# A change to a kernel

A Trainium2 kernel in raw Bass. Each change is traced through the code before it is run; then its result is given, and at the end why.

## The inputs

From the reference program:

~~~python
kernel_name = 'mk_early_fusion_embed_d1_tok_img768_r4_34a771'
~~~

The reference program's inputs, by name, type and shape:

~~~text
x: float32 [8, 3, 518, 518]
x_txt: int32 [8, 32]
L0_tok_conv_w: float32 [192, 3, 16, 16]
L0_tok_conv_b: float32 [192]
L0_tok_pos_table: float32 [1024, 192]
L0_txt_weight: float32 [192, 50257]
L0_attn_W_attn: float32 [192, 576]
L0_attn_b_attn: float32 [576]
L0_attn_P_q: float32 [192, 96]
L0_attn_P_k: float32 [192, 96]
L0_attn_P_v: float32 [192, 96]
L0_attn_W_back: float32 [96, 192]
L0_attn_W_proj: float32 [192, 192]
L0_attn_b_proj: float32 [192]
L0_ffn_w1: float32 [768, 192]
L0_ffn_g1: float32 [192]
L0_ffn_w2: float32 [192, 768]
L0_ffn_g2: float32 [768]
~~~

## The kernel

This version passes the check below. Parts that the changes do not touch are left out, as marked.

~~~python
from contextlib import ExitStack
import concourse.bass as bass
from concourse import mybir
F32 = mybir.dt.float32
BF16 = mybir.dt.bfloat16
I32 = mybir.dt.int32
ALU = mybir.AluOpType
ACT = mybir.ActivationFunctionType
AX_X = mybir.AxisListType.X
P = 128
B, C_IN, IMG, PATCH = 8, 3, 518, 16
SIDE = IMG // PATCH
NPATCH = SIDE * SIDE
NTXT = 32
S = NPATCH + NTXT
D, DC, H = 192, 96, 12
HD = DC // H
DH = D // 2
DFF = 768
KC = C_IN * PATCH * PATCH
KT = KC // P
NT = NPATCH // P
NTT = NT + 1
GRP = 4
W = GRP * P
HALVES = NT // GRP
NGRP = B * HALVES
TXT_TILES = B * NTXT // P
NPART = 6
KROWS = NPART * HD
MROW = 64
KALL = MROW + 3
VW = HD + 1
TOK = B * S
CT = TOK // P
FT = DFF // P
UPW = DFF // 2
NEG = -1.0e30
MAGIC = 1.5 * 2.0 ** 23
LN_EPS, RMS_EPS, Q_EPS = 1e-5, 1e-6, 1e-5
PARTS_Q = (0, 1, 2, 0, 1, 0)
PARTS_K = (0, 0, 0, 1, 1, 2)
def s2_chunks(j):
    left = S - P * j
    n = -(-left // 512)
    w = -(-left // (n * 32)) * 32
    return [(c * w, min(w, left - c * w)) for c in range(n)]
CHUNKS = [(j, a, w) for j in range(NTT) for a, w in s2_chunks(j)]
NS2 = len(CHUNKS)
DONE_AT = [max(n for n, c in enumerate(CHUNKS) if c[0] == j) + 1 for j in range(NTT)]
POFF = [sum(S - P * i for i in range(j)) for j in range(NTT)]
PCOLS = POFF[NT] + NTXT
S1_USES = [(i, 0, P * (i + 1)) for i in range(NT)] + [(NT, 0, NPATCH), (NT, NPATCH, NTXT)]
NS1 = len(S1_USES) + 2
RING2, RING3 = 2, 3
CONSTANTS = 7
NSETUP = 14
SUM_STEPS = 9 + NT + 2
WEIGHT_STEPS = SUM_STEPS + 16
FIRST, SECOND = 11, 9
NORM = 6
def early_fusion_kernel(nc, xT, idx, conv_w, conv_b, pos, emb, w_attn, p_q, p_k, p_v, w_back, w_proj, b_proj,
                        w1, g1, w2, g2, out):
    q_dram = nc.dram_tensor("q_stacked", (B, DC, NPART, S), BF16, kind="Internal").ap()
    k_dram = nc.dram_tensor("k_stacked", (B, DC, NPART, S), BF16, kind="Internal").ap()
    v_dram = nc.dram_tensor("v_tiles", (B, H, P, NTT, VW), F32, kind="Internal").ap()
    h_dram = nc.dram_tensor("embedded", (B, S, D), F32, kind="Internal").ap()
    h2_dram = nc.dram_tensor("attended", (TOK, D), F32, kind="Internal").ap()
    with ExitStack() as ctx:
        def sb(name, shape, dt=F32):
            return ctx.enter_context(nc.sbuf_tensor(name, shape, dt))
        def sem(name):
            return ctx.enter_context(nc.semaphore(name))
        psum = ctx.enter_context(nc.psum_tensor("psum", [P, 8, 512], F32))
        identf = sb("identf", [P, P])
        ident = sb("ident", [P, P], BF16)
        tri = sb("tri", [P, P], BF16)
        ones = sb("ones", [P, P])
# ... lines 79 to 84 left out
        wat = sb("wat", [DH, 6, D + 1])
        pqkv = sb("pqkv", [DH, 6, DC])
        wqkv = sb("wqkv", [DH + 1, 2, 3, DC])
        wbt = sb("wbt", [DH, 2, DC])
        wpj = sb("wpj", [DH, 2, D])
        wout = sb("wout", [DC + 1, D])
        w1f = sb("w1f", [DH, 2, DFF])
        w2f = sb("w2f", [P, FT, D])
        w1q = sb("w1q", [DH, 2, DFF], BF16)
# ... lines 94 to 107 left out
        zT = sb("zT", [DH + 1, 2, W])
        split = sb("split", [DC, 2, 3, W], BF16)
        rest = sb("rest", [DC, 2, W])
        vA = sb("vA", [P, H, GRP, VW])
        qs = sb("qs", [P, RING2, S], BF16)
        ks = sb("ks", [P, RING2, S], BF16)
        vs = sb("vs", [P, RING2, NTT, VW])
        pT = sb("pT", [P, RING2, PCOLS])
        nmax = sb("nmax", [P, NTT + 1])
        nmrest = sb("nmrest", [P, NTT])
        nmparts = sb("nmparts", [P, NTT, 3], BF16)
        rden = sb("rden", [P, NTT])
        cx = sb("cx", [P, NTT, DC])
        cxT = sb("cxT", [DC + 1, RING3, P])
        hB = sb("hB", [P, NTT, D])
        h2B = sb("h2B", [P, RING3, D])
        hC = sb("hC", [P, RING3, D])
# ... lines 125 to 139 left out
        setup_loaded = sem("setup_loaded")
        const_step = sem("const_step")
        weights_step = sem("weights_step")
# ... lines 143 to 154 left out
        qkv_loaded = [sem("qkv_loaded0"), sem("qkv_loaded1")]
        hB_loaded = sem("hB_loaded")
        s1_done, s1_read = sem("s1_done"), sem("s1_read")
        parts_step, parts_ready = sem("parts_step"), sem("parts_ready")
        s2_done, exp_done = sem("s2_done"), sem("exp_done")
        av_done, rden_ready, av_read = sem("av_done"), sem("rden_ready"), sem("av_read")
        cxT_done, cxT_copied = sem("cxT_done"), sem("cxT_copied")
        proj_done, h2_ready = sem("proj_done"), sem("h2_ready")
        h2_stored = [sem(f"h2_stored{i}") for i in range(RING3)]
        hC_loaded = [sem(f"hC_loaded{i}") for i in range(RING3)]
# ... lines 165 to 173 left out
        def own_wait(eng):
            eng.sem_inc(waits_met, 1)
# ... lines 176 to 185 left out
        def stage_b(eng, before, head_step, after):
            with eng.Fori(0, B) as b:
                before(b)
                with eng.Fori(0, H // 2 - 1) as pair:
                    for par in range(RING2):
                        head_step(b, pair, par, True)
                head_step(b, H // 2 - 1, 0, True)
                head_step(b, H // 2 - 1, 1, False)
                after(b)
# ... lines 195 to 197 left out
        vP = psum[:, 6, 0:GRP * DC].rearrange("p (t c) -> p t c", t=GRP)
        s1P = [psum[:, 2 * i:2 * i + 2, :].rearrange("p a b -> p (a b)") for i in range(RING2)]
        s2P = [psum[:, 4 + i, :] for i in range(RING3)]
        avP = psum[:, 7, 0:NTT * VW].rearrange("p (t c) -> p t c", t=NTT)
        cxTP = [psum[0:DC, 4 + i, 0:P] for i in range(RING3)]
        projP = [psum[:, i, 0:D] for i in range(RING3)]
        x1TP = psum[0:DH, 0, 0:P].bitcast(BF16).rearrange("p (a t) -> p a t", a=2)
        upP = psum[:, 1:3, 0:UPW]
        x2TP = psum[:, 3, 0:FT * P // 2].bitcast(BF16).rearrange("p (f t) -> p f t", f=FT)
        downP = psum[:, 4, 0:D]
        foldP = [psum[0:DH + 1, a, 0:3 * DC].rearrange("p (m c) -> p m c", m=3) for a in range(2)]
        woutP = psum[0:DC, 2, 0:D]
        wsumP = psum[:, 3, 0:2]
        @block.sync
        def _(sp):
            sp.dma_start(idx_sb[:], idx).then_inc(idx_loaded, 16)
            sp.dma_start(wat[:], w_attn).then_inc(setup_loaded, 16)
            sp.dma_start(pqkv[:, 0:2, :], p_q).then_inc(setup_loaded, 16)
            sp.dma_start(pqkv[:, 2:4, :], p_k).then_inc(setup_loaded, 16)
# ... lines 217 to 219 left out
            sp.dma_start(posb[:], pos).then_inc(setup_loaded, 16)
            sp.dma_start(convb[:], conv_b.partition_broadcast(P)).then_inc(setup_loaded, 16)
            sp.dma_start(g1b[:], g1.partition_broadcast(P)).then_inc(setup_loaded, 16)
            sp.dma_start(g2b[:], g2.partition_broadcast(P)).then_inc(setup_loaded, 16)
            sp.dma_start(wbt[:], w_back).then_inc(setup_loaded, 16)
            sp.dma_start(wpj[:], w_proj).then_inc(setup_loaded, 16)
            sp.dma_start(wout[DC:DC + 1, :], b_proj).then_inc(setup_loaded, 16)
            sp.dma_start(w1f[:], w1).then_inc(setup_loaded, 16)
            sp.dma_start(w2f[:], w2).then_inc(setup_loaded, 16)
            sp.dma_start(xt[:, 1], xT[1]).then_inc(x_loaded[1], 16)
            def store_group(g, b, half, tiles):
# ... lines 231 to 263 left out
            def batch_stores(b, prefetch):
                for half in range(HALVES):
                    g = b * HALVES + half
                    if prefetch:
                        sp.wait_ge(conv_done, g * GRP + GRP)
                        sp.dma_start(xt[:, half], xT[bass.ds(g + RING2, 1)].rearrange("a p k t -> (a p) k t")
                                     ).then_inc(x_loaded[half], 16)
                    store_group(g, b, half, GRP)
# ... lines 272 to 279 left out
            with sp.Fori(0, B) as b:
                sp.wait_ge(h2_ready, b * NTT + RING3)
                sp.dma_start(hB[:, 0:NT, :], h_dram[bass.ds(b, 1), 0:NPATCH, :].rearrange("a (t p) d -> (a p) t d", p=P)
                             ).then_inc(hB_loaded, 16)
                sp.dma_start(hB[0:NTXT, NT, :], h_dram[bass.ds(b, 1), NPATCH:S, :].rearrange("a t d -> (a t) d")
                             ).then_inc(hB_loaded, 16)
                with sp.Fori(0, H // 2) as pair:
                    for par in range(2):
                        head = pair * 2 + par
                        sp.wait_ge(av_done, b * H + head + 1)
                        sp.dma_start(qs[0:KROWS, par, :],
                                     q_dram[bass.ds(b, 1), bass.ds(head * HD, HD)].rearrange("a r s t -> (a r s) t")
                                     ).then_inc(qkv_loaded[par], 16)
                        sp.dma_start(ks[0:KROWS, par, :],
                                     k_dram[bass.ds(b, 1), bass.ds(head * HD, HD)].rearrange("a r s t -> (a r s) t")
                                     ).then_inc(qkv_loaded[par], 16)
                        sp.dma_start(vs[:, par, 0:NT, :],
                                     v_dram[bass.ds(b, 1), bass.ds(head, 1), :, 0:NT, :]
                                     .rearrange("a h p t c -> (a h p) t c")).then_inc(qkv_loaded[par], 16)
                        sp.dma_start(vs[0:NTXT, par, NT, :],
                                     v_dram[bass.ds(b, 1), bass.ds(head, 1), 0:NTXT, NT, :]
                                     .rearrange("a h p c -> (a h p) c")).then_inc(qkv_loaded[par], 16)
                for t in range(NTT):
                    rows = P if t < NT else NTXT
                    sp.wait_ge(h2_ready, b * NTT + t + 1 + RING3)
                    sp.dma_start(h2_dram[bass.ds(b * S + t * P, rows), :],
                                 h2B[0:rows, t % RING3, :]).then_inc(h2_stored[t % RING3], 16)
            for k in range(RING3):
                sp.wait_ge(h2_stored[k], 16 * (1 + B * NTT // RING3))
            def load_tile(row, k):
                sp.dma_start(hC[:, k, :], h2_dram[row, :]).then_inc(hC_loaded[k], 16)
# ... lines 311 to 325 left out
        def _(pool):
            for s, n in ((h_ready, RING2), (h_stored[0], 16), (h_stored[1], 16), (zT_done, 1), (zT_copied, 2), (v_done, 1),
                         (rest_ready, 2), (v_copied, 1), (qk_stored, 16 * 2 * NPART), (v_stored, 16),
                         (av_done, RING2), (s1_read, RING2), (exp_done, RING3), (av_read, 1), (cxT_done, 1),
                         (cxT_copied, RING3), (proj_done, RING3), (h2_ready, RING3), *((q, 16) for q in h2_stored),
                         *((q, 16) for q in out_stored), (x1T_done, 1), (x1T_copied, 1), (gelu_done, 1), (x2T_done, 1),
                         (x2T_copied, 1), (second_step, SECOND)):
                pool.sem_inc(s, n)
# ... lines 334 to 362 left out
                def link(m, ins):
                    ins.then_inc(norm_step, 1)
                    pool.wait_ge(norm_step, t * NORM + m)
# ... lines 366 to 387 left out
        def _(act):
            def group_a(g, tiles):
                cols = tiles * P
                act.wait_ge(zT_done, g + 2)
                act.wait_ge(v_done, g + 1)
                for a in range(2):
                    nc.scalar.copy(zT[0:DH, a, 0:cols], zTP[a][:, 0:cols]).then_inc(zT_copied, 1)
                act.wait_ge(qk_stored, g * (16 * 2 * NPART) + 16 * 2 * NPART)
                for which in range(2):
                    act.wait_ge(qk_done, g * 2 + which + 1)
                    nc.scalar.copy(split[:, which, 0, 0:cols], qkP[which][:, 0:cols]).then_inc(hi_ready, 1)
                act.wait_ge(v_done, g + 2)
                act.wait_ge(v_stored, g * 16 + 16)
                for t in range(tiles):
                    last = nc.scalar.copy(vA[:, :, t, 0:HD], vP[:, t, :].rearrange("p (h c) -> p h c", h=H))
                last.then_inc(v_copied, 1)
            act.wait_ge(weights_step, WEIGHT_STEPS)
            with act.Fori(0, NGRP) as g:
                group_a(g, GRP)
            group_a(NGRP, TXT_TILES)
            def exps(b, pair, par, following):
                seq = b * H + pair * 2 + par
                act.wait_ge(av_done, seq + 1)
                for n, (j, a, w) in enumerate(CHUNKS):
                    rows = P if j < NT else NTXT
                    act.wait_ge(s2_done, seq * NS2 + n + 1)
                    nc.scalar.activation(pT[0:rows, par, POFF[j] + a:POFF[j] + a + w], s2P[n % RING3][0:rows, 0:w],
                                         ACT.Exp).then_inc(exp_done, 1)
            def context_out(b):
                for t in range(NTT):
                    n = b * NTT + t
                    rows = P if t < NT else NTXT
                    act.wait_ge(cxT_done, n + 2)
                    act.wait_ge(proj_done, n + 1)
                    nc.scalar.copy(cxT[0:DC, t % RING3, 0:rows], cxTP[t % RING3][:, 0:rows]).then_inc(cxT_copied, 1)
            stage_b(act, lambda b: None, exps, context_out)
            def up_first(t, k, lap):
                act.wait_ge(x1T_done, t + 2)
                nc.scalar.copy(x1T[:], x1TP).then_inc(x1T_copied, 1)
                act.wait_ge(up_done, t + 1)
                act.wait_ge(first_step, t * FIRST + FIRST)
                nc.scalar.activation(gl[:, k, :].rearrange("p (a f) -> p a f", a=2), upP, ACT.Gelu,
                                     scale=stC[:, k, 13:14]).then_inc(gelu_done, 1)
            def down_second(t, k, lap):
                act.wait_ge(x2T_done, t + 2)
                nc.scalar.copy(x2T[:], x2TP).then_inc(x2T_copied, 1)
            stage_c(act, up_first, down_second)
        @block.vector
        def _(dve):
            count = [0]
            def link(ins):
                count[0] += 1
                ins.then_inc(weights_step, 1)
                dve.wait_ge(weights_step, count[0])
            for ap, value in ((ones[:], 1.0), (zT[DH:DH + 1, 1, :], 1.0), (vA[:, :, :, HD], 1.0), (cxT[DC:DC + 1], 1.0),
                              (qs[32:MROW], 0.0), (qs[MROW:96], 0.0), (ks[32:MROW], 0.0), (ks[MROW:96], 1.0),
                              (nmax[:], 0.0)):
                link(nc.vector.memset(ap, value))
            dve.wait_ge(setup_loaded, 16 * NSETUP)
            for t in range(NT):
                link(nc.vector.tensor_tensor(posb[:, t, :], posb[:, t, :], convb[:], ALU.add))
# ... lines 449 to 455 left out
                factor = HD ** -0.5 if m == 0 else 1.0
                for a in range(2):
                    link(nc.vector.tensor_scalar(wqkv[0:DH + a, a, m, :], foldP[a][0:DH + a, m, :], factor, None, ALU.mult))
            link(nc.vector.tensor_copy(wout[0:DC, :], woutP))
            link(nc.vector.tensor_scalar(wscale[:], wsumP, 1.0 / (D * DFF), Q_EPS, ALU.mult, ALU.max))
            link(nc.vector.reciprocal(winv[:], wscale[:]))
            link(nc.vector.tensor_scalar(wdq[:], wscale[:], 1.0 / 127.0, None, ALU.mult))
# ... lines 463 to 510 left out
            def maxima(seq):
                for u, (i, k0, w) in enumerate(S1_USES):
                    rows = P if i < NT else NTXT
                    col = i + (k0 > 0)
                    dve.wait_ge(s1_done, seq * NS1 + u + 1)
                    nc.vector.tensor_reduce(nmax[0:rows, col:col + 1], s1P[u % RING2][0:rows, 0:w], AX_X, ALU.max,
                                            negate=True).then_inc(s1_read, 1)
                dve.wait_ge(s1_read, seq * NS1 + len(S1_USES) + RING2)
                nc.vector.tensor_tensor(nmax[0:NTXT, NT:NTT], nmax[0:NTXT, NT:NTT], nmax[0:NTXT, NTT:NTT + 1], ALU.min
                                        ).then_inc(parts_step, 1)
                dve.wait_ge(parts_step, seq * 4 + 1)
                nc.vector.tensor_copy(nmparts[:, :, 0], nmax[:, 0:NTT]).then_inc(parts_step, 1)
                dve.wait_ge(parts_step, seq * 4 + 2)
                nc.vector.tensor_tensor(nmrest[:], nmax[:, 0:NTT], nmparts[:, :, 0], ALU.subtract).then_inc(parts_step, 1)
                dve.wait_ge(parts_step, seq * 4 + 3)
                nc.vector.tensor_copy(nmparts[:, :, 1], nmrest[:]).then_inc(parts_step, 1)
                dve.wait_ge(parts_step, seq * 4 + 4)
                nc.vector.tensor_tensor(nmparts[:, :, 2], nmrest[:], nmparts[:, :, 1], ALU.subtract
                                        ).then_inc(parts_ready, 1)
            def maxima_in(seq, par):
                dve.wait_ge(s1_done, seq * NS1 + NS1 - 1)
                nc.vector.tensor_copy(qs[MROW:KALL, par, 0:NPATCH], s1P[0][MROW:KALL, :]).then_inc(s1_read, 1)
                dve.wait_ge(s1_done, seq * NS1 + NS1)
                nc.vector.tensor_copy(qs[MROW:KALL, par, NPATCH:S], s1P[1][MROW:KALL, 0:NTXT]).then_inc(s1_read, 1)
            def head_step(b, pair, par, following):
                seq = b * H + pair * 2 + par
                if following:
                    maxima(seq + 1)
                av = avP
                dve.wait_ge(av_done, seq + 1 + RING2)
                nc.vector.reciprocal(rden[:, 0:NT], av[:, 0:NT, HD]).then_inc(rden_ready, 1)
                nc.vector.reciprocal(rden[0:NTXT, NT:NTT], av[0:NTXT, NT:NTT, HD]).then_inc(rden_ready, 1)
                dve.wait_ge(cxT_done, b * NTT + 1)
                dve.wait_ge(rden_ready, seq * 2 + 2)
                col = bass.ds((pair * 2 + par) * HD, HD)
                nc.vector.tensor_tensor(cx[:, 0:NT, col], av[:, 0:NT, 0:HD],
                                        rden[:, 0:NT].unsqueeze(2).to_broadcast([P, NT, HD]), ALU.mult)
                nc.vector.tensor_tensor(cx[0:NTXT, NT, col], av[0:NTXT, NT, 0:HD],
                                        rden[0:NTXT, NT:NTT].to_broadcast([NTXT, HD]), ALU.mult).then_inc(av_read, 1)
                if following:
                    maxima_in(seq + 1, 1 - par)
            def first_maxima(b):
                maxima(b * H)
                maxima_in(b * H, 0)
            def residual(b):
                dve.wait_ge(hB_loaded, b * 32 + 32)
                for t in range(NTT):
                    n = b * NTT + t
                    rows = P if t < NT else NTXT
                    dve.wait_ge(proj_done, n + 1 + RING3)
                    dve.wait_ge(h2_stored[t % RING3], (b * (NTT // RING3) + t // RING3) * 16 + 16)
                    nc.vector.tensor_tensor(h2B[0:rows, t % RING3, :], projP[t % RING3][0:rows], hB[0:rows, t, :], ALU.add
                                            ).then_inc(h2_ready, 1)
            stage_b(dve, first_maxima, head_step, residual)
            def quant_first(t, k, lap):
                s, h = stC[:, k, :], hC[:, k, :]
                base = t * FIRST
                def link(m, ins):
                    ins.then_inc(first_step, 1)
                    dve.wait_ge(first_step, base + m)
# ... lines 571 to 590 left out
                def link(m, ins):
                    ins.then_inc(second_step, 1)
                    dve.wait_ge(second_step, base + m)
# ... lines 594 to 613 left out
        def _(pe):
# ... lines 615 to 628 left out
            def group_a(g, half, lap, tiles):
                n0 = g * GRP
                if half is not None:
                    pe.wait_ge(x_loaded[half], lap * 16 + 16)
                    for t in range(tiles):
                        pe.wait_ge(h_ready, n0 + t + 1)
                        for k in range(KT):
                            last = mm(convP[t % RING2], xt[:, half, k, t * P:t * P + P], convw[:, k, :],
                                      start=k == 0, stop=k == KT - 1)
                        last.then_inc(conv_done, 1)
                pe.wait_ge(zT_copied, g * 2 + 2)
                for t in range(tiles):
                    pe.wait_ge(z_ready, n0 + t + 1)
                    for a in range(2):
                        last = nc.tensor.transpose(zTP[a][:, t * P:t * P + P], zA[:, t, a * DH:a * DH + DH], identf[:])
                last.then_inc(zT_done, 1)
                cols = tiles * P
                pe.wait_ge(zT_copied, g * 2 + 4)
                for which in range(2):
                    pe.wait_ge(rest_ready, g * 2 + which + 1)
                    for a in range(2):
                        last = mm(qkP[which][:, 0:cols], wqkv[0:DH + a, a, which, :], zT[0:DH + a, a, 0:cols],
                                  start=a == 0, stop=a == 1)
                    last.then_inc(qk_done, 1)
                pe.wait_ge(v_copied, g + 1)
                for t in range(tiles):
                    for a in range(2):
                        last = mm(vP[:, t, :], zT[0:DH + a, a, t * P:t * P + P], wqkv[0:DH + a, a, 2, :],
                                  start=a == 0, stop=a == 1)
                last.then_inc(v_done, 1)
# ... lines 659 to 662 left out
            def row_scores(seq, par, u):
                i, k0, w = S1_USES[u]
                rows = P if i < NT else NTXT
                place = s1P[u % RING2]
                pe.wait_ge(s1_read, seq * NS1 + u + 1)
                if rows < P:
                    own_wait(pe)
                diag = P * i - k0 if i < NT or k0 else None
                for c in range(0, w, 512):
                    cw = min(512, w - c)
                    last = mm(place[0:rows, c:c + cw], qs[0:KROWS, par, P * i:P * i + rows],
                              ks[0:KROWS, par, k0 + c:k0 + c + cw], start=True, stop=True, skip_group_check=True)
                    if diag is not None and c <= diag < c + cw:
                        last = mm(place[0:rows, diag:diag + rows], tri[0:rows, 0:rows], ident[0:rows, 0:rows],
                                  start=False, stop=True, skip_group_check=True)
                last.then_inc(s1_done, 1)
            def maxima_as_rows(seq):
                pe.wait_ge(parts_ready, seq + 1)
                pe.wait_ge(s1_read, seq * NS1 + NS1 - 1)
                for t in range(NT):
                    last = mm(s1P[0][MROW:KALL, P * t:P * t + P], nmparts[:, t, :], ident[:], start=True, stop=True)
                last.then_inc(s1_done, 1)
                pe.wait_ge(s1_read, seq * NS1 + NS1)
                own_wait(pe)
                mm(s1P[1][MROW:KALL, 0:NTXT], nmparts[0:NTXT, NT, :], ident[0:NTXT, 0:NTXT], start=True, stop=True
                   ).then_inc(s1_done, 1)
            def row_pass(seq, par):
                for u in range(len(S1_USES)):
                    row_scores(seq, par, u)
                maxima_as_rows(seq)
            def first_maxima(b):
                pe.wait_ge(qkv_loaded[0], b * (64 * (H // 2)) + 64)
                row_pass(b * H, 0)
            def head_step(b, pair, par, following):
                seq = b * H + pair * 2 + par
                def times_v(j):
                    pe.wait_ge(exp_done, seq * NS2 + DONE_AT[j] + RING3)
                    keys = P if j < NT else NTXT
                    if keys < P:
                        own_wait(pe)
                    for i in range(j, NTT):
                        rows = P if i < NT else NTXT
                        col = POFF[j] + P * (i - j)
                        last = mm(avP[0:rows, i, :], pT[0:keys, par, col:col + rows], vs[0:keys, par, j, :],
                                  start=(j == 0 and i == 0), stop=(i == j), skip_group_check=True)
                    if j == NT:
                        last.then_inc(av_done, 1)
                pe.wait_ge(s1_read, seq * NS1 + NS1 + RING2)
                if following:
                    lap = b * (H // 2) + pair + par
                    pe.wait_ge(qkv_loaded[1 - par], lap * 64 + 64)
                pe.wait_ge(av_read, seq + 1)
                n = 0
                for j in range(NTT):
                    keys = P if j < NT else NTXT
                    for a, w in s2_chunks(j):
                        place = s2P[n % RING3]
                        pe.wait_ge(exp_done, seq * NS2 + n + 1)
                        if keys < P:
                            own_wait(pe)
                        last = mm(place[0:keys, 0:w], ks[0:KALL, par, P * j:P * j + keys],
                                  qs[0:KALL, par, P * j + a:P * j + a + w], start=True, stop=True, skip_group_check=True)
                        if a == 0:
                            last = mm(place[0:keys, 0:keys], ident[0:keys, 0:keys], tri[0:keys, 0:keys],
                                      start=False, stop=True, skip_group_check=True)
                        last.then_inc(s2_done, 1)
                        n += 1
                    if following:
                        row_scores(seq + 1, 1 - par, j)
                        if j == NT:
                            row_scores(seq + 1, 1 - par, j + 1)
                    if j:
                        times_v(j - 1)
                times_v(NT)
                if following:
                    maxima_as_rows(seq + 1)
            def project(b):
                pe.wait_ge(av_read, b * H + H + 1)
                for t in range(NTT):
                    n = b * NTT + t
                    rows = P if t < NT else NTXT
                    pe.wait_ge(cxT_copied, n + 1)
                    if rows < P:
                        own_wait(pe)
                    nc.tensor.transpose(cxTP[t % RING3][:, 0:rows], cx[0:rows, t, :], identf[0:rows, 0:rows]
                                        ).then_inc(cxT_done, 1)
                    pe.wait_ge(h2_ready, n + 1)
                    pe.wait_ge(cxT_copied, n + 1 + RING3)
                    mm(projP[t % RING3][0:rows], cxT[:, t % RING3, 0:rows], wout[:], start=True, stop=True
                       ).then_inc(proj_done, 1)
                pe.wait_ge(h2_ready, b * NTT + NTT + RING3)
            stage_b(pe, first_maxima, head_step, project)
            def up_first(t, k, lap):
# ... lines 756 to 778 left out
def kernel(**inputs):
# ... lines 780 to 783 left out
    def tiles(x, rows):
        return np.ascontiguousarray(x.reshape(x.shape[0] // rows, rows, -1).transpose(1, 0, 2))
    side = SIDE * PATCH
    patches = a["x"][:, :, :side, :side].reshape(B, C_IN, SIDE, PATCH, SIDE, PATCH)
    patches = patches.transpose(1, 3, 5, 0, 2, 4).reshape(KT, P, NGRP, W)
    pos_ids = patch_positions()
    arrays = {
        "xT": np.ascontiguousarray(patches.transpose(2, 1, 0, 3)),
        "idx": np.ascontiguousarray(a["x_txt"].reshape(TXT_TILES, P).T),
        "conv_w": tiles(a["L0_tok_conv_w"].reshape(D, KC).T, P),
# ... lines 794 to 797 left out
        "p_q": tiles(a["L0_attn_P_q"], DH),
        "p_k": tiles(a["L0_attn_P_k"], DH),
        "p_v": tiles(a["L0_attn_P_v"], DH),
        "w_back": tiles(a["L0_attn_W_back"].T, DH),
        "w_proj": tiles(a["L0_attn_W_proj"], DH),
        "b_proj": a["L0_attn_b_proj"].reshape(1, D),
        "w1": tiles(a["L0_ffn_w1"].T, DH),
        "g1": a["L0_ffn_g1"],
        "w2": tiles(a["L0_ffn_w2"].T, P),
        "g2": a["L0_ffn_g2"],
    }
    nc = bacc.Bacc("TRN2", target_bir_lowering=False, num_devices=1)
    args = [nc.dram_tensor(f"in_{name}", x.shape, mybir.dt.from_np(x.dtype), kind="ExternalInput").ap()
            for name, x in arrays.items()]
    args.append(nc.dram_tensor("out_tokens", (TOK, D), F32, kind="ExternalOutput").ap())
# ... lines 813 to 815 left out
def patch_positions():
    import numpy as np
    boundaries = np.arange(1.0 / SIDE, 1.0, 1.0 / SIDE, dtype=np.float32)
    frac = np.arange(0.0, 1.0 - 1e-06, 1.0 / SIDE, dtype=np.float32)
    at = np.searchsorted(boundaries, frac, side="right")
    return (at[:, None] * SIDE + at).reshape(-1)
~~~

## The check

Each version is built for the chip and then run in the instruction-level simulator with its race detector on. The run must end, and the outputs must be finite and agree with the reference within bounds. A version can fail by a data race, a semaphore race, a deadlock, NaN or inf, wrong values, a read of memory that it has not written, or a refusal by the build. The simulator fills memory that was never written with NaN and refuses most reads of bytes that still belong to an earlier tile.

## Change 1, to the kernel above

~~~diff
--- before.py
+++ after.py
@@ -45,25 +45,30 @@
     n = -(-left // 512)
     w = -(-left // (n * 32)) * 32
     return [(c * w, min(w, left - c * w)) for c in range(n)]
-CHUNKS = [(j, a, w) for j in range(NTT) for a, w in s2_chunks(j)]
+ORDER = range(NT, -1, -1)
+CHUNKS = [(j, a, w) for j in ORDER for a, w in s2_chunks(j)]
 NS2 = len(CHUNKS)
 DONE_AT = [max(n for n, c in enumerate(CHUNKS) if c[0] == j) + 1 for j in range(NTT)]
 POFF = [sum(S - P * i for i in range(j)) for j in range(NTT)]
 PCOLS = POFF[NT] + NTXT
 S1_USES = [(i, 0, P * (i + 1)) for i in range(NT)] + [(NT, 0, NPATCH), (NT, NPATCH, NTXT)]
-NS1 = len(S1_USES) + 2
+NS1 = len(S1_USES)
+S1_AT = [2, 1, 1, 1, 1, 1, 1, 2]
+RUNS = [(0, 512), (512, 512), (NPATCH, NTXT)]
+CR = H * VW
 RING2, RING3 = 2, 3
 CONSTANTS = 7
-NSETUP = 14
+NSETUP = 16
 SUM_STEPS = 9 + NT + 2
 WEIGHT_STEPS = SUM_STEPS + 16
 FIRST, SECOND = 11, 9
 NORM = 6
 def early_fusion_kernel(nc, xT, idx, conv_w, conv_b, pos, emb, w_attn, p_q, p_k, p_v, w_back, w_proj, b_proj,
-                        w1, g1, w2, g2, out):
+                        sum_rows, row_of_ones, w1, g1, w2, g2, out):
     q_dram = nc.dram_tensor("q_stacked", (B, DC, NPART, S), BF16, kind="Internal").ap()
     k_dram = nc.dram_tensor("k_stacked", (B, DC, NPART, S), BF16, kind="Internal").ap()
     v_dram = nc.dram_tensor("v_tiles", (B, H, P, NTT, VW), F32, kind="Internal").ap()
+    c_dram = nc.dram_tensor("context", (B, CR, S), F32, kind="Internal").ap()
     h_dram = nc.dram_tensor("embedded", (B, S, D), F32, kind="Internal").ap()
     h2_dram = nc.dram_tensor("attended", (TOK, D), F32, kind="Internal").ap()
     with ExitStack() as ctx:
@@ -85,9 +90,9 @@
         wat = sb("wat", [DH, 6, D + 1])
         pqkv = sb("pqkv", [DH, 6, DC])
         wqkv = sb("wqkv", [DH + 1, 2, 3, DC])
-        wbt = sb("wbt", [DH, 2, DC])
+        wbt = sb("wbt", [DH, 2, CR])
         wpj = sb("wpj", [DH, 2, D])
-        wout = sb("wout", [DC + 1, D])
+        wout = sb("wout", [CR + 1, D])
         w1f = sb("w1f", [DH, 2, DFF])
         w2f = sb("w2f", [P, FT, D])
         w1q = sb("w1q", [DH, 2, DFF], BF16)
@@ -116,9 +121,11 @@
         nmax = sb("nmax", [P, NTT + 1])
         nmrest = sb("nmrest", [P, NTT])
         nmparts = sb("nmparts", [P, NTT, 3], BF16)
-        rden = sb("rden", [P, NTT])
-        cx = sb("cx", [P, NTT, DC])
-        cxT = sb("cxT", [DC + 1, RING3, P])
+        av = sb("av", [96, RING2, 512])
+        cx = sb("cx", [CR, S])
+        sumrow = sb("sumrow", [CR, CR])
+        rden = sb("rden", [CR, S])
+        cxn = sb("cxn", [CR + 1, S])
         hB = sb("hB", [P, NTT, D])
         h2B = sb("h2B", [P, RING3, D])
         hC = sb("hC", [P, RING3, D])
@@ -157,8 +164,11 @@
         s1_done, s1_read = sem("s1_done"), sem("s1_read")
         parts_step, parts_ready = sem("parts_step"), sem("parts_ready")
         s2_done, exp_done = sem("s2_done"), sem("exp_done")
-        av_done, rden_ready, av_read = sem("av_done"), sem("rden_ready"), sem("av_read")
-        cxT_done, cxT_copied = sem("cxT_done"), sem("cxT_copied")
+        maxT_done, maxT_in = sem("maxT_done"), sem("maxT_in")
+        av_done, av_read = sem("av_done"), sem("av_read")
+        cx_placed = [sem("cx_placed0"), sem("cx_placed1")]
+        cx_loaded = sem("cx_loaded")
+        sums_done, rden_ready, cxn_ready = sem("sums_done"), sem("rden_ready"), sem("cxn_ready")
         proj_done, h2_ready = sem("proj_done"), sem("h2_ready")
         h2_stored = [sem(f"h2_stored{i}") for i in range(RING3)]
         hC_loaded = [sem(f"hC_loaded{i}") for i in range(RING3)]
@@ -198,15 +208,15 @@
         vP = psum[:, 6, 0:GRP * DC].rearrange("p (t c) -> p t c", t=GRP)
         s1P = [psum[:, 2 * i:2 * i + 2, :].rearrange("p a b -> p (a b)") for i in range(RING2)]
         s2P = [psum[:, 4 + i, :] for i in range(RING3)]
-        avP = psum[:, 7, 0:NTT * VW].rearrange("p (t c) -> p t c", t=NTT)
-        cxTP = [psum[0:DC, 4 + i, 0:P] for i in range(RING3)]
+        avP = psum[0:96, 7, :]
+        sumsP = [psum[0:CR, 4 + i, 0:S // 3] for i in range(RING3)]
         projP = [psum[:, i, 0:D] for i in range(RING3)]
         x1TP = psum[0:DH, 0, 0:P].bitcast(BF16).rearrange("p (a t) -> p a t", a=2)
         upP = psum[:, 1:3, 0:UPW]
         x2TP = psum[:, 3, 0:FT * P // 2].bitcast(BF16).rearrange("p (f t) -> p f t", f=FT)
         downP = psum[:, 4, 0:D]
         foldP = [psum[0:DH + 1, a, 0:3 * DC].rearrange("p (m c) -> p m c", m=3) for a in range(2)]
-        woutP = psum[0:DC, 2, 0:D]
+        woutP = psum[0:CR, 2, 0:D]
         wsumP = psum[:, 3, 0:2]
         @block.sync
         def _(sp):
@@ -223,7 +233,9 @@
             sp.dma_start(g2b[:], g2.partition_broadcast(P)).then_inc(setup_loaded, 16)
             sp.dma_start(wbt[:], w_back).then_inc(setup_loaded, 16)
             sp.dma_start(wpj[:], w_proj).then_inc(setup_loaded, 16)
-            sp.dma_start(wout[DC:DC + 1, :], b_proj).then_inc(setup_loaded, 16)
+            sp.dma_start(wout[CR:CR + 1, :], b_proj).then_inc(setup_loaded, 16)
+            sp.dma_start(sumrow[:], sum_rows).then_inc(setup_loaded, 16)
+            sp.dma_start(cxn[CR:CR + 1, :], row_of_ones).then_inc(setup_loaded, 16)
             sp.dma_start(w1f[:], w1).then_inc(setup_loaded, 16)
             sp.dma_start(w2f[:], w2).then_inc(setup_loaded, 16)
             sp.dma_start(xt[:, 1], xT[1]).then_inc(x_loaded[1], 16)
@@ -283,22 +295,35 @@
                              ).then_inc(hB_loaded, 16)
                 sp.dma_start(hB[0:NTXT, NT, :], h_dram[bass.ds(b, 1), NPATCH:S, :].rearrange("a t d -> (a t) d")
                              ).then_inc(hB_loaded, 16)
-                with sp.Fori(0, H // 2) as pair:
+                def load_head(head, par):
+                    sp.wait_ge(av_done, b * H + head + 1)
+                    for ring, dram in ((qs, q_dram), (ks, k_dram)):
+                        sp.dma_start(ring[0:KROWS, par, :],
+                                     dram[bass.ds(b, 1), bass.ds(head * HD, HD)].rearrange("a r s t -> (a r s) t")
+                                     ).then_inc(qkv_loaded[par], 16)
+                    sp.dma_start(vs[:, par, 0:NT, :],
+                                 v_dram[bass.ds(b, 1), bass.ds(head, 1), :, 0:NT, :]
+                                 .rearrange("a h p t c -> (a h p) t c")).then_inc(qkv_loaded[par], 16)
+                    sp.dma_start(vs[0:NTXT, par, NT, :],
+                                 v_dram[bass.ds(b, 1), bass.ds(head, 1), 0:NTXT, NT, :]
+                                 .rearrange("a h p c -> (a h p) c")).then_inc(qkv_loaded[par], 16)
+                def place_context(head, par):
+                    sp.wait_ge(av_read, b * H + head + 2)
+                    for r, (q0, w) in enumerate(RUNS):
+                        sp.dma_start(c_dram[bass.ds(b, 1), bass.ds(head * VW, VW), q0:q0 + w].rearrange("a r t -> (a r) t"),
+                                     av[32 * r:32 * r + VW, par, 0:w]).then_inc(cx_placed[par], 16)
+                load_head(0, 0)
+                load_head(1, 1)
+                with sp.Fori(0, H // 2 - 1) as pair:
                     for par in range(2):
-                        head = pair * 2 + par
-                        sp.wait_ge(av_done, b * H + head + 1)
-                        sp.dma_start(qs[0:KROWS, par, :],
-                                     q_dram[bass.ds(b, 1), bass.ds(head * HD, HD)].rearrange("a r s t -> (a r s) t")
-                                     ).then_inc(qkv_loaded[par], 16)
-                        sp.dma_start(ks[0:KROWS, par, :],
-                                     k_dram[bass.ds(b, 1), bass.ds(head * HD, HD)].rearrange("a r s t -> (a r s) t")
-                                     ).then_inc(qkv_loaded[par], 16)
-                        sp.dma_start(vs[:, par, 0:NT, :],
-                                     v_dram[bass.ds(b, 1), bass.ds(head, 1), :, 0:NT, :]
-                                     .rearrange("a h p t c -> (a h p) t c")).then_inc(qkv_loaded[par], 16)
-                        sp.dma_start(vs[0:NTXT, par, NT, :],
-                                     v_dram[bass.ds(b, 1), bass.ds(head, 1), 0:NTXT, NT, :]
-                                     .rearrange("a h p c -> (a h p) c")).then_inc(qkv_loaded[par], 16)
+                        load_head(pair * 2 + par + 2, par)
+                        place_context(pair * 2 + par, par)
+                place_context(H - 2, 0)
+                place_context(H - 1, 1)
+                for par in range(2):
+                    sp.wait_ge(cx_placed[par], b * (48 * (H // 2)) + 48 * (H // 2) + 48)
+                own_wait(sp)
+                sp.dma_start(cx[:], c_dram[bass.ds(b, 1)].rearrange("a r t -> (a r) t")).then_inc(cx_loaded, 16)
                 for t in range(NTT):
                     rows = P if t < NT else NTXT
                     sp.wait_ge(h2_ready, b * NTT + t + 1 + RING3)
@@ -326,8 +351,8 @@
         def _(pool):
             for s, n in ((h_ready, RING2), (h_stored[0], 16), (h_stored[1], 16), (zT_done, 1), (zT_copied, 2), (v_done, 1),
                          (rest_ready, 2), (v_copied, 1), (qk_stored, 16 * 2 * NPART), (v_stored, 16),
-                         (av_done, RING2), (s1_read, RING2), (exp_done, RING3), (av_read, 1), (cxT_done, 1),
-                         (cxT_copied, RING3), (proj_done, RING3), (h2_ready, RING3), *((q, 16) for q in h2_stored),
+                         (av_done, RING2), (s1_read, RING2), (maxT_in, 2), (exp_done, RING3), (av_read, 1), (cx_placed[0], 48), (cx_placed[1], 48),
+                         (sums_done, 3), (rden_ready, 3), (cxn_ready, 3), (proj_done, NTT), (h2_ready, RING3), *((q, 16) for q in h2_stored),
                          *((q, 16) for q in out_stored), (x1T_done, 1), (x1T_copied, 1), (gelu_done, 1), (x2T_done, 1),
                          (x2T_copied, 1), (second_step, SECOND)):
                 pool.sem_inc(s, n)
@@ -405,6 +430,11 @@
             with act.Fori(0, NGRP) as g:
                 group_a(g, GRP)
             group_a(NGRP, TXT_TILES)
+            def maxima_in(seq, par):
+                act.wait_ge(maxT_done, seq * 2 + 1)
+                nc.scalar.copy(qs[MROW:KALL, par, 0:NPATCH], s1P[0][MROW:KALL, :]).then_inc(maxT_in, 1)
+                act.wait_ge(maxT_done, seq * 2 + 2)
+                nc.scalar.copy(qs[MROW:KALL, par, NPATCH:S], s1P[1][MROW:KALL, 0:NTXT]).then_inc(maxT_in, 1)
             def exps(b, pair, par, following):
                 seq = b * H + pair * 2 + par
                 act.wait_ge(av_done, seq + 1)
@@ -413,14 +443,13 @@
                     act.wait_ge(s2_done, seq * NS2 + n + 1)
                     nc.scalar.activation(pT[0:rows, par, POFF[j] + a:POFF[j] + a + w], s2P[n % RING3][0:rows, 0:w],
                                          ACT.Exp).then_inc(exp_done, 1)
-            def context_out(b):
-                for t in range(NTT):
-                    n = b * NTT + t
-                    rows = P if t < NT else NTXT
-                    act.wait_ge(cxT_done, n + 2)
-                    act.wait_ge(proj_done, n + 1)
-                    nc.scalar.copy(cxT[0:DC, t % RING3, 0:rows], cxTP[t % RING3][:, 0:rows]).then_inc(cxT_copied, 1)
-            stage_b(act, lambda b: None, exps, context_out)
+                if following:
+                    maxima_in(seq + 1, 1 - par)
+                act.wait_ge(av_done, seq + 1 + RING2)
+                act.wait_ge(cx_placed[par], (b * (H // 2) + pair) * 48 + 48)
+                nc.scalar.copy(av[:, par, :], avP).then_inc(av_read, 1)
+            act.wait_ge(weights_step, WEIGHT_STEPS)
+            stage_b(act, lambda b: maxima_in(b * H, 0), exps, lambda b: None)
             def up_first(t, k, lap):
                 act.wait_ge(x1T_done, t + 2)
                 nc.scalar.copy(x1T[:], x1TP).then_inc(x1T_copied, 1)
@@ -439,7 +468,7 @@
                 count[0] += 1
                 ins.then_inc(weights_step, 1)
                 dve.wait_ge(weights_step, count[0])
-            for ap, value in ((ones[:], 1.0), (zT[DH:DH + 1, 1, :], 1.0), (vA[:, :, :, HD], 1.0), (cxT[DC:DC + 1], 1.0),
+            for ap, value in ((ones[:], 1.0), (zT[DH:DH + 1, 1, :], 1.0), (vA[:, :, :, HD], 1.0), (psum[:, 7, :], 0.0),
                               (qs[32:MROW], 0.0), (qs[MROW:96], 0.0), (ks[32:MROW], 0.0), (ks[MROW:96], 1.0),
                               (nmax[:], 0.0)):
                 link(nc.vector.memset(ap, value))
@@ -456,7 +485,7 @@
                 factor = HD ** -0.5 if m == 0 else 1.0
                 for a in range(2):
                     link(nc.vector.tensor_scalar(wqkv[0:DH + a, a, m, :], foldP[a][0:DH + a, m, :], factor, None, ALU.mult))
-            link(nc.vector.tensor_copy(wout[0:DC, :], woutP))
+            link(nc.vector.tensor_copy(wout[0:CR, :], woutP))
             link(nc.vector.tensor_scalar(wscale[:], wsumP, 1.0 / (D * DFF), Q_EPS, ALU.mult, ALU.max))
             link(nc.vector.reciprocal(winv[:], wscale[:]))
             link(nc.vector.tensor_scalar(wdq[:], wscale[:], 1.0 / 127.0, None, ALU.mult))
@@ -515,7 +544,7 @@
                     dve.wait_ge(s1_done, seq * NS1 + u + 1)
                     nc.vector.tensor_reduce(nmax[0:rows, col:col + 1], s1P[u % RING2][0:rows, 0:w], AX_X, ALU.max,
                                             negate=True).then_inc(s1_read, 1)
-                dve.wait_ge(s1_read, seq * NS1 + len(S1_USES) + RING2)
+                dve.wait_ge(s1_read, seq * NS1 + NS1 + RING2)
                 nc.vector.tensor_tensor(nmax[0:NTXT, NT:NTT], nmax[0:NTXT, NT:NTT], nmax[0:NTXT, NTT:NTT + 1], ALU.min
                                         ).then_inc(parts_step, 1)
                 dve.wait_ge(parts_step, seq * 4 + 1)
@@ -527,41 +556,29 @@
                 dve.wait_ge(parts_step, seq * 4 + 4)
                 nc.vector.tensor_tensor(nmparts[:, :, 2], nmrest[:], nmparts[:, :, 1], ALU.subtract
                                         ).then_inc(parts_ready, 1)
-            def maxima_in(seq, par):
-                dve.wait_ge(s1_done, seq * NS1 + NS1 - 1)
-                nc.vector.tensor_copy(qs[MROW:KALL, par, 0:NPATCH], s1P[0][MROW:KALL, :]).then_inc(s1_read, 1)
-                dve.wait_ge(s1_done, seq * NS1 + NS1)
-                nc.vector.tensor_copy(qs[MROW:KALL, par, NPATCH:S], s1P[1][MROW:KALL, 0:NTXT]).then_inc(s1_read, 1)
-            def head_step(b, pair, par, following):
-                seq = b * H + pair * 2 + par
+            def next_maxima(b, pair, par, following):
                 if following:
-                    maxima(seq + 1)
-                av = avP
-                dve.wait_ge(av_done, seq + 1 + RING2)
-                nc.vector.reciprocal(rden[:, 0:NT], av[:, 0:NT, HD]).then_inc(rden_ready, 1)
-                nc.vector.reciprocal(rden[0:NTXT, NT:NTT], av[0:NTXT, NT:NTT, HD]).then_inc(rden_ready, 1)
-                dve.wait_ge(cxT_done, b * NTT + 1)
-                dve.wait_ge(rden_ready, seq * 2 + 2)
-                col = bass.ds((pair * 2 + par) * HD, HD)
-                nc.vector.tensor_tensor(cx[:, 0:NT, col], av[:, 0:NT, 0:HD],
-                                        rden[:, 0:NT].unsqueeze(2).to_broadcast([P, NT, HD]), ALU.mult)
-                nc.vector.tensor_tensor(cx[0:NTXT, NT, col], av[0:NTXT, NT, 0:HD],
-                                        rden[0:NTXT, NT:NTT].to_broadcast([NTXT, HD]), ALU.mult).then_inc(av_read, 1)
-                if following:
-                    maxima_in(seq + 1, 1 - par)
-            def first_maxima(b):
-                maxima(b * H)
-                maxima_in(b * H, 0)
-            def residual(b):
+                    maxima(b * H + pair * 2 + par + 1)
+            def normalise(b):
+                for c in range(3):
+                    n = b * 3 + c
+                    cols = slice(c * (S // 3), (c + 1) * (S // 3))
+                    dve.wait_ge(sums_done, n + 1 + 3)
+                    nc.vector.reciprocal(rden[:, cols], sumsP[c]).then_inc(rden_ready, 1)
+                    dve.wait_ge(rden_ready, n + 1 + 3)
+                    if c == 0:
+                        dve.wait_ge(proj_done, b * NTT + NTT)
+                    nc.vector.tensor_tensor(cxn[0:CR, cols], cx[:, cols], rden[:, cols], ALU.mult
+                                            ).then_inc(cxn_ready, 1)
                 dve.wait_ge(hB_loaded, b * 32 + 32)
                 for t in range(NTT):
                     n = b * NTT + t
                     rows = P if t < NT else NTXT
-                    dve.wait_ge(proj_done, n + 1 + RING3)
+                    dve.wait_ge(proj_done, n + 1 + NTT)
                     dve.wait_ge(h2_stored[t % RING3], (b * (NTT // RING3) + t // RING3) * 16 + 16)
                     nc.vector.tensor_tensor(h2B[0:rows, t % RING3, :], projP[t % RING3][0:rows], hB[0:rows, t, :], ALU.add
                                             ).then_inc(h2_ready, 1)
-            stage_b(dve, first_maxima, head_step, residual)
+            stage_b(dve, lambda b: maxima(b * H), next_maxima, normalise)
             def quant_first(t, k, lap):
                 s, h = stC[:, k, :], hC[:, k, :]
                 base = t * FIRST
@@ -665,6 +682,8 @@
                 rows = P if i < NT else NTXT
                 place = s1P[u % RING2]
                 pe.wait_ge(s1_read, seq * NS1 + u + 1)
+                if u < RING2:
+                    pe.wait_ge(maxT_in, seq * 2 + u + 1)
                 if rows < P:
                     own_wait(pe)
                 diag = P * i - k0 if i < NT or k0 else None
@@ -678,42 +697,41 @@
                 last.then_inc(s1_done, 1)
             def maxima_as_rows(seq):
                 pe.wait_ge(parts_ready, seq + 1)
-                pe.wait_ge(s1_read, seq * NS1 + NS1 - 1)
                 for t in range(NT):
                     last = mm(s1P[0][MROW:KALL, P * t:P * t + P], nmparts[:, t, :], ident[:], start=True, stop=True)
-                last.then_inc(s1_done, 1)
-                pe.wait_ge(s1_read, seq * NS1 + NS1)
-                own_wait(pe)
+                last.then_inc(maxT_done, 1)
                 mm(s1P[1][MROW:KALL, 0:NTXT], nmparts[0:NTXT, NT, :], ident[0:NTXT, 0:NTXT], start=True, stop=True
-                   ).then_inc(s1_done, 1)
-            def row_pass(seq, par):
-                for u in range(len(S1_USES)):
-                    row_scores(seq, par, u)
-                maxima_as_rows(seq)
+                   ).then_inc(maxT_done, 1)
             def first_maxima(b):
                 pe.wait_ge(qkv_loaded[0], b * (64 * (H // 2)) + 64)
-                row_pass(b * H, 0)
+                for u in range(NS1):
+                    row_scores(b * H, 0, u)
+                maxima_as_rows(b * H)
             def head_step(b, pair, par, following):
                 seq = b * H + pair * 2 + par
+                started = [False] * len(RUNS)
                 def times_v(j):
                     pe.wait_ge(exp_done, seq * NS2 + DONE_AT[j] + RING3)
                     keys = P if j < NT else NTXT
-                    if keys < P:
+                    if j == NT:
+                        pe.wait_ge(av_read, seq + 1)
                         own_wait(pe)
-                    for i in range(j, NTT):
-                        rows = P if i < NT else NTXT
-                        col = POFF[j] + P * (i - j)
-                        last = mm(avP[0:rows, i, :], pT[0:keys, par, col:col + rows], vs[0:keys, par, j, :],
-                                  start=(j == 0 and i == 0), stop=(i == j), skip_group_check=True)
-                    if j == NT:
-                        last.then_inc(av_done, 1)
-                pe.wait_ge(s1_read, seq * NS1 + NS1 + RING2)
+                    for r, (q0, w) in enumerate(RUNS):
+                        lo = max(P * j, q0)
+                        if lo >= q0 + w:
+                            continue
+                        col = POFF[j] + lo - P * j
+                        last = mm(avP[32 * r:32 * r + VW, lo - q0:w], vs[0:keys, par, j, :],
+                                  pT[0:keys, par, col:col + q0 + w - lo], start=not started[r], stop=True,
+                                  skip_group_check=True)
+                        started[r] = True
+                    return last
+                pe.wait_ge(maxT_in, seq * 2 + 2 + 2)
                 if following:
                     lap = b * (H // 2) + pair + par
                     pe.wait_ge(qkv_loaded[1 - par], lap * 64 + 64)
-                pe.wait_ge(av_read, seq + 1)
-                n = 0
-                for j in range(NTT):
+                n, u = 0, 0
+                for step_n, j in enumerate(ORDER):
                     keys = P if j < NT else NTXT
                     for a, w in s2_chunks(j):
                         place = s2P[n % RING3]
@@ -727,28 +745,28 @@
                                       start=False, stop=True, skip_group_check=True)
                         last.then_inc(s2_done, 1)
                         n += 1
-                    if following:
-                        row_scores(seq + 1, 1 - par, j)
-                        if j == NT:
-                            row_scores(seq + 1, 1 - par, j + 1)
-                    if j:
-                        times_v(j - 1)
-                times_v(NT)
+                    if following and step_n < len(S1_AT):
+                        for _ in range(S1_AT[step_n]):
+                            row_scores(seq + 1, 1 - par, u)
+                            u += 1
+                    if step_n:
+                        times_v(ORDER[step_n - 1])
                 if following:
                     maxima_as_rows(seq + 1)
+                times_v(0).then_inc(av_done, 1)
             def project(b):
-                pe.wait_ge(av_read, b * H + H + 1)
+                pe.wait_ge(cx_loaded, b * 16 + 16)
+                for c in range(3):
+                    n = b * 3 + c
+                    pe.wait_ge(rden_ready, n + 1)
+                    mm(sumsP[c], sumrow[:], cx[:, c * (S // 3):(c + 1) * (S // 3)], start=True, stop=True
+                       ).then_inc(sums_done, 1)
+                pe.wait_ge(cxn_ready, b * 3 + 3 + 3)
                 for t in range(NTT):
                     n = b * NTT + t
                     rows = P if t < NT else NTXT
-                    pe.wait_ge(cxT_copied, n + 1)
-                    if rows < P:
-                        own_wait(pe)
-                    nc.tensor.transpose(cxTP[t % RING3][:, 0:rows], cx[0:rows, t, :], identf[0:rows, 0:rows]
-                                        ).then_inc(cxT_done, 1)
                     pe.wait_ge(h2_ready, n + 1)
-                    pe.wait_ge(cxT_copied, n + 1 + RING3)
-                    mm(projP[t % RING3][0:rows], cxT[:, t % RING3, 0:rows], wout[:], start=True, stop=True
+                    mm(projP[t % RING3][0:rows], cxn[:, P * t:P * t + rows], wout[:], start=True, stop=True
                        ).then_inc(proj_done, 1)
                 pe.wait_ge(h2_ready, b * NTT + NTT + RING3)
             stage_b(pe, first_maxima, head_step, project)
@@ -787,6 +805,12 @@
     patches = a["x"][:, :, :side, :side].reshape(B, C_IN, SIDE, PATCH, SIDE, PATCH)
     patches = patches.transpose(1, 3, 5, 0, 2, 4).reshape(KT, P, NGRP, W)
     pos_ids = patch_positions()
+    w_back = np.zeros((D, H, VW), np.float32)
+    w_back[:, :, 0:HD] = a["L0_attn_W_back"].T.reshape(D, H, HD)
+    sum_rows = np.zeros((H, VW, H, VW), np.float32)
+    for h in range(H):
+        sum_rows[h, HD, h, :] = 1.0
+    sum_rows = sum_rows.reshape(CR, CR)
     arrays = {
         "xT": np.ascontiguousarray(patches.transpose(2, 1, 0, 3)),
         "idx": np.ascontiguousarray(a["x_txt"].reshape(TXT_TILES, P).T),
@@ -798,9 +822,11 @@
         "p_q": tiles(a["L0_attn_P_q"], DH),
         "p_k": tiles(a["L0_attn_P_k"], DH),
         "p_v": tiles(a["L0_attn_P_v"], DH),
-        "w_back": tiles(a["L0_attn_W_back"].T, DH),
+        "w_back": tiles(w_back.reshape(D, CR), DH),
         "w_proj": tiles(a["L0_attn_W_proj"], DH),
         "b_proj": a["L0_attn_b_proj"].reshape(1, D),
+        "sum_rows": sum_rows,
+        "row_of_ones": np.ones((1, S), np.float32),
         "w1": tiles(a["L0_ffn_w1"].T, DH),
         "g1": a["L0_ffn_g1"],
         "w2": tiles(a["L0_ffn_w2"].T, P),
~~~

### Trace

Step 1. Hunks in order.
- Constants: `ORDER` reverses `CHUNKS`; `NS1` 12→10; `S1_AT`, `RUNS`, `CR` = 108 are new; `NSETUP` 14→16.
- Signature and DRAM: two inputs, `c_dram`.
- SBUF: `wbt`, `wout` reshaped; `av`, `cx`, `sumrow`, `rden`, `cxn` replace `rden`, `cx`, `cxT`.
- Semaphores: `maxT_*`, `cx_placed`, `cx_loaded`, `sums_done`, `cxn_ready` come; `cxT_*` go.
- PSUM views: `avP` bank 7, partitions 0-95; `sumsP` banks 4-6; `woutP` 108 rows.
- SP: three setup loads; `load_head`, `place_context`, load of `cx`.
- Pool: seeds. ACT: `maxima_in`, copy of `avP`; `context_out` gone.
- DVE: bank 7 memset, `next_maxima`, `normalise`.
- PE: `maxT_in` waits, `times_v` transposed and reversed, `project` by sums.
- Host: padded `w_back`, `sum_rows`, ones.

Step 2. Chunks. S = 1056, NT = 8. Chunk counts for j = 8..0 are 1,1,1,1,2,2,2,2,3, so NS2 = 15, a multiple of RING3. `DONE_AT` becomes 1 for j=8, 2 for j=7, 15 for j=0. The PE loop and the ACT loop both run `ORDER`, so chunk n names the same bank 4+n%3 on both sides. The seed of 3 on `exp_done` makes `seq * NS2 + n + 1` wait for chunk n-3. `POFF` still goes by j. Consistent.

Step 3. Row maxima counts. `S1_AT` sums to 2+6+2 = 10 = NS1, spent in steps 0..7. u=0 of seq 1 waits `s1_read` >= 11, which is seed 2 plus nine reads, that is u=8, the last user of `s1P[0]`. u=1 waits 12, u=9 on `s1P[1]`. The two `mm`s of `maxima_as_rows` no longer wait for `s1_read`; does something else hold them? `parts_ready` comes after `dve.wait_ge(s1_read, seq * NS1 + NS1 + RING2)`, so all ten reductions have ended.

Reuse after the ACT copy: `pe.wait_ge(maxT_in, seq * 2 + u + 1)`; for seq 1 these are 3 and 4 with seed 2, exactly the two copies of seq 0. The head itself waits `seq * 2 + 4`, so the `qs` rows 64:67 are in place. The copy into slot 1-par follows `maxT_done` of seq+1, issued on PE after every read of that slot by head seq-1. That closes the race on `qs`.

Step 4. The K=32 matmul of `maxima_as_rows` loses `own_wait(pe)`. In the kernel above it stood between the second `s1_read` wait and this `mm`; that wait is gone too. The operand `nmparts` was waited for before the eight preceding matmuls of the same queue, and the Trainium skill's TensorE page says matmuls start and complete in program order; what may move is a weight load, pulled ahead of matmuls in flight, and here those matmuls had already passed `parts_ready`. The body of `own_wait` is one line, `eng.sem_inc(waits_met, 1)`. Nothing printed breaks.

Step 5. Accumulation in bank 7. Does the reversed order lose or double a partial sum? j=8: only r=2, lo=1024, `avP[64:73, 0:32]`, start. j=7: r=1, lo=896, columns 384:512, start; r=2 columns 0:32 accumulate. j=6: r=1 columns 256:512, no start: 256:384 have clear bits and overwrite, 384:512 add. j=4: r=1 columns 0:512. j=3: r=0 columns 384:512, start. j=0: r=0 0:512, r=1 0:512, r=2 0:32.

The skill's PSUM page says the start clears the whole 2 KiB bank for the quadrants written; the three runs lie at partitions 0, 32 and 64, one quadrant each, so no start clears another run. Each run has its own start, with `started` fresh per head. `col` for j=3, r=1 is POFF[3]+128, width 512, ending at POFF[3]+640, within 672. Widths never exceed 512, and both operands are fp32. Right sums.

Step 6. The ACT copy reads all of `avP`, also rows 9..31 and columns 32:512 of r=2. Are these written? The DVE memset `(psum[:, 7, :], 0.0)` replaces the `cxT` memset one for one, so the count 9 in `SUM_STEPS` holds, and ACT waits `WEIGHT_STEPS`. Stage A's PSUM views are partly left out; the values in those bytes are discarded anyway, since the DMA takes `av[32 * r:32 * r + VW, par, 0:w]`.

PE's first write of a head's sums, in `times_v(8)`, waits `av_read` >= seq+1; with seed 1 that is head seq-1's copy. Copy and matmul in one bank are ordered.

Step 7. Cycle among SP, ACT and PE? SP loads heads 0 and 1, waiting `av_done` 1, 2 (seeded). Pair 0, par 0: `load_head(2,0)` waits 3, head 0 finished; `place_context(0,0)` waits `av_read` 2, its copy. ACT's copy of head 0 follows `maxima_in(1)`, which needs PE's `maxima_as_rows(1)`, issued before `times_v(0)` and needing only DVE's reductions. Head 2's copy wants `cx_placed[0]` 96 = seed 48 plus three DMAs. Last: loads reach head 11 at pair 4; heads 10 and 11 are placed after the loop. PE head 1 needs head 2's load, held by head 0 only. No cycle appears.

Step 8. `cx_placed`: 288 per batch per parity; SP waits b*288+336, all placed. Batch 1's first ACT wait is 336, the same value. No two groups are in flight on one semaphore: head 2's DMAs follow the ACT copy that waited 96. The DRAM read of `c_dram` follows these full counts, as the skill's DMA page asks. `cx` of batch b+1 overwrites bytes last read by DVE before `h2_ready` of batch b, which SP awaits in its store loop.

Step 9. `project` and `normalise`. `sumsP` takes 352 fp32 columns, in one bank. `sumrow[(h,8),(h,c)]` = 1 repeats each denominator over its nine rows, so the reciprocals are of positive sums. DVE waits `sums_done` n+4, then `rden_ready` n+4 before using `rden`, so the same-engine read is fenced. `cx` and `rden` start at partition 0, both SBUF. `cxn[108]` comes from the setup DMA counted among the 16; DVE awaits it before the later weight steps. PE's own opening waits are left out, but `cxn_ready` from DVE carries the order. PE waits `cxn_ready` b*3+6 for three products.

`proj_done` is seeded 9: DVE waits n+10, and b*9+9 before rewriting `cxn`; for b=1 that is 18, every projection of batch 0. Banks 4-6 were last read by ACT `exps`, before the copies that lead to `cx_loaded`. Banks 0-2 were read by `maxima_in`, waited for at the head's start.

Step 10. Weights and host. `w_back` is zero at c=8, so the ones in those `cxn` rows add nothing; `wout` row 108 holds the bias. Dict order matches the signature. The lines folding `wbt` are left out; its last axis is now 108, matching `woutP`. SBUF grows about 12 KiB a partition net; the total cannot be formed from the printed declarations, and the largest printed one, `pT`, is 39168 bytes.

Step 11. Seeds: Pool's increments of `sums_done`, `rden_ready`, `cxn_ready` and `proj_done` precede waits that need the full sum, so a wait met early by the wrong increments is not found.

Step 12. No fault survives. The riskiest access is the partial-column accumulation in bank 7 across three quadrants, closed by `start=not started[r]` with one start per quadrant; next is the ACT copy, closed by `pe.wait_ge(av_read, seq + 1)`. The left-out weight folding keeps some doubt. The forecast is a pass.

Verdict before the run: it passes the check (chance of passing: 79 in 100).

### Result

The version passed the check.

## Why change 1 passed

A near version deadlocked:

~~~text
DeadlockException: Deadlock detected!
simulate(): machine quiescent with 11 timeline(s) still parked — deadlock:
  Core 0: PE waits for DVE, DVE waits for PE.
  The program has branches, so an instruction said to be still to come may never run.
  Core 0: PE is stuck at I-2924 (Matmult, kernel.py:692): s1_read (Sem132) is 12 and must be >= 13. DVE I-1771 (TensorReduce, kernel.py:545) adds 1 on each pass of its loop, and DVE is stuck in that loop at I-1848; 39 more instructions would add to it.
[cut]
~~~

From that version to this one:

~~~diff
--- before.py
+++ after.py
@@ -53,5 +53,5 @@
 PCOLS = POFF[NT] + NTXT
 S1_USES = [(i, 0, P * (i + 1)) for i in range(NT)] + [(NT, 0, NPATCH), (NT, NPATCH, NTXT)]
-NS1 = len(S1_USES) + 2
+NS1 = len(S1_USES)
 S1_AT = [2, 1, 1, 1, 1, 1, 1, 2]
 RUNS = [(0, 512), (512, 512), (NPATCH, NTXT)]
@@ -545,5 +545,5 @@
                     nc.vector.tensor_reduce(nmax[0:rows, col:col + 1], s1P[u % RING2][0:rows, 0:w], AX_X, ALU.max,
                                             negate=True).then_inc(s1_read, 1)
-                dve.wait_ge(s1_read, seq * len(S1_USES) + len(S1_USES) + RING2)
+                dve.wait_ge(s1_read, seq * NS1 + NS1 + RING2)
                 nc.vector.tensor_tensor(nmax[0:NTXT, NT:NTT], nmax[0:NTXT, NT:NTT], nmax[0:NTXT, NTT:NTT + 1], ALU.min
                                         ).then_inc(parts_step, 1)
@@ -682,5 +682,5 @@
                 rows = P if i < NT else NTXT
                 place = s1P[u % RING2]
-                pe.wait_ge(s1_read, seq * len(S1_USES) + u + 1)
+                pe.wait_ge(s1_read, seq * NS1 + u + 1)
                 if u < RING2:
                     pe.wait_ge(maxT_in, seq * 2 + u + 1)
@@ -705,5 +705,5 @@
             def first_maxima(b):
                 pe.wait_ge(qkv_loaded[0], b * (64 * (H // 2)) + 64)
-                for u in range(len(S1_USES)):
+                for u in range(NS1):
                     row_scores(b * H, 0, u)
                 maxima_as_rows(b * H)
~~~

The easiest place to break was the row-maxima count. The change moves `maxima_as_rows` from `s1_done` to the new `maxT_done`, and the reads of its rows from `s1_read` to `maxT_in`. Each head now adds only ten to `s1_done` and ten to `s1_read`, one for each entry of `S1_USES`. `NS1 = len(S1_USES)` makes the stride ten as well, including in DVE's `dve.wait_ge(s1_done, seq * NS1 + u + 1)`, which both versions share.

The near version kept `NS1 = len(S1_USES) + 2`, that is 12, while its PE wait already read `seq * len(S1_USES) + u + 1`. For seq 1, u=0, DVE then asks for `s1_done` 13. PE has given ten for head 0 and two more for u=0 and u=1, so 12. At u=2 PE asks for `s1_read` 10+2+1 = 13, while the seed of 2 and ten reductions give 12. That is the message's "is 12 and must be >= 13" at a Matmult, with the TensorReduce as its missing incrementer. The part of the message shown does not print DVE's own wait, but I-1848 is likely this reduction of seq 1. The rule comes from the code: a wait's stride must equal the increments made per trip.

The trace in hindsight. The forecast was right. Step 3 decided it, by counting ten reads per head and checking the `s1_read` waits 11 and 12. It did not quote `dve.wait_ge(s1_done, seq * NS1 + u + 1)`, the wait that the near version starves, so the risk is only partly closed on the page. Steps 6, 9 and 10 rested on left-out stage A, PE and weight lines. The pass settles those doubts for the simulator: the build found space, and no race or unwritten read was reported. It settles nothing about the chip, which was not run.

To carry over. When increments are moved off a counting semaphore, recount what one trip still adds and check the stride in every wait on it, on both engines, at the second trip.
